# Cross-attention followed by a ternary-weight gated feed-forward, for 64 batches

A Trainium2 kernel in raw Bass, and a series of changes to it. Each change is traced through the code, then its result is given.

Each engine except sync runs its own `step` function, with eight unrolled steps, a hardware loop of eight steps per turn, and an unrolled tail that drains four lagging stages. Step i computes scores and softmax for batch i, attention values for i - 1, the output projection for i - 2, the gate and up products for i - 3 and the down product for i - 4. Inputs arrive in groups of four batches in two alternating slots, and the tensor engine works in eight PSUM banks that the scalar and vector engines empty. GpSimd normalises each group, adds the bias and forms the dequantisation scales. Ordering between engines is by counting semaphores, most of which rise once per batch, chunk or group and are awaited at computed counts.

## The inputs

The reference program's inputs, by name, type and shape:

~~~text
x: float32 [64, 128, 128]
ctx_768: float32 [64, 77, 96]
L0_xattn_Wq: float32 [128, 1024]
L0_xattn_Wk: float32 [96, 1024]
L0_xattn_Wv: float32 [96, 1024]
L0_xattn_Wo: float32 [1024, 128]
L0_xattn_bo: float32 [128]
L0_ffn_w_gate: float32 [512, 128]
L0_ffn_w_up: float32 [512, 128]
L0_ffn_w_down: float32 [128, 512]
~~~

## The kernel

This version passes the check below.

~~~python
from contextlib import ExitStack
import concourse.bass as bass
from concourse import mybir
F32 = mybir.dt.float32
F32R = mybir.dt.float32r
BF16 = mybir.dt.bfloat16
ALU = mybir.AluOpType
ACT = mybir.ActivationFunctionType
AX = mybir.AxisListType
BATCHES, TOKENS, DIM = 64, 128, 128
KEYS, CTX_DIM = 77, 96
HEADS, HEAD_DIM = 16, 64
HIDDEN = 512
INNER = HEADS * HEAD_DIM
KP = KEYS + 1
KROWS = 128
GROUP = 4
GROUPS = BATCHES // GROUP
UNROLL = 2 * GROUP
LAG = 4
OD = HEAD_DIM + 1
HC = 4
CHUNKS = HEADS // HC
EPS = 1e-5
QMAX = 127.0
TINY = 1e-5
ROUND = 1.5 * 2.0 ** 23
SCALE = HEAD_DIM ** -0.5
S_COLS = (6 * KP, 6 * KP, 4 * KP)
def later(i, n):
    return not isinstance(i, int) or i >= n
def runs(b):
    return not isinstance(b, int) or 0 <= b < BATCHES
def next_group(i):
    return not isinstance(i, int) or i < BATCHES - GROUP
def has_next(i):
    return not isinstance(i, int) or i < BATCHES - 1
def steps(eng, step):
    for i in range(UNROLL):
        step(i, i, i // GROUP, 0)
    with eng.Fori(1, BATCHES // UNROLL - 1) as turn:
        for j in range(UNROLL):
            step(turn * UNROLL + j, j, turn * 2 + j // GROUP, turn)
    for i in range(BATCHES - UNROLL, BATCHES + LAG):
        step(i, i % UNROLL, i // GROUP, i // UNROLL)
def build(nc, x_d, ctx_d, wq_d, wk_d, wv_d, wo_d, bo_d, wf_d, out_d):
    with ExitStack() as stack:
        def sb(name, shape, dt=F32):
            return stack.enter_context(nc.sbuf_tensor(name, shape, dt))
        def bank(name):
            return stack.enter_context(nc.psum_tensor(name, [128, 512], F32))
        def sem(name):
            return stack.enter_context(nc.semaphore(name))
        at_hi = sb("at_hi", [CTX_DIM, HEADS, DIM], F32R)
        at_lo = sb("at_lo", [CTX_DIM, HEADS, DIM], F32R)
        wv_hi = sb("wv_hi", [CTX_DIM, INNER], F32R)
        wv_lo = sb("wv_lo", [CTX_DIM, INNER], F32R)
        wo = sb("wo", [128, INNER // 128, DIM])
        bo = sb("bo", [128, DIM])
        tern = sb("tern", [128, 3, HIDDEN], BF16)
        ident = sb("ident", [128, 128])
        mean_ones = sb("mean_ones", [128, 128])
        minus_half = sb("minus_half", [128, GROUP])
        eps = sb("eps", [128, GROUP])
        wsum = sb("wsum", [128, 3])
        wmean = sb("wmean", [128, 3])
        wscale = sb("wscale", [128, 3])
        wdeq = sb("wdeq", [128, 3])
        x_in = sb("x_in", [128, 2, GROUP, DIM])
        xn = sb("xn", [128, 2, GROUP, DIM])
        xb = sb("xb", [128, 2, GROUP, DIM])
        ctx_in = sb("ctx_in", [CTX_DIM, 2, GROUP, KP])
        ctx_hi = sb("ctx_hi", [CTX_DIM, 2, GROUP, KP], F32R)
        ctx_lo = sb("ctx_lo", [CTX_DIM, 2, GROUP, KP], F32R)
        g_hi = sb("g_hi", [128, 2, GROUP, HEADS * KP], F32R)
        g_lo = sb("g_lo", [128, 2, GROUP, HEADS * KP], F32R)
        out_sb = sb("out_sb", [128, 2, GROUP, DIM])
        bst1 = sb("bst1", [128, 2, GROUP, 6])
        mv1 = sb("mv1", [128, 2, GROUP, 2])
        rstd1 = sb("rstd1", [128, 2, GROUP])
        xt_hi = sb("xt_hi", [128, 2, TOKENS], F32R)
        xt_lo = sb("xt_lo", [128, 2, TOKENS], F32R)
        rowmax = sb("rowmax", [128, 2, HEADS])
        prob = sb("prob", [128, 2, HEADS, KP])
        prob_t = sb("prob_t", [KROWS, HEADS, TOKENS])
        val = sb("val", [KROWS, 2, HEADS, OD])
        orcp = sb("orcp", [128, 2, HEADS])
        o_sb = sb("o_sb", [128, 2, INNER])
        ot_sb = sb("ot_sb", [128, INNER])
        x1 = sb("x1", [128, GROUP, DIM])
        bst2 = sb("bst2", [128, 2, 6])
        mv2 = sb("mv2", [128, 2, 2])
        rstd2 = sb("rstd2", [128, 2])
        x2n = sb("x2n", [128, DIM])
        xmax = sb("xmax", [128, 2])
        xstep = sb("xstep", [128, 2])
        xscale = sb("xscale", [128, 2])
        x2r = sb("x2r", [128, DIM])
        x2t = sb("x2t", [128, TOKENS], BF16)
        fdeq = sb("fdeq", [128, 2, 2])
        hdeq = sb("hdeq", [128, 2])
        hbuf = sb("hbuf", [128, 4, HIDDEN])
        th, gs, hh, hr = (hbuf[:, n, :] for n in range(4))
        hmax = sb("hmax", [128, 2])
        hstep = sb("hstep", [128, 2])
        hscale = sb("hscale", [128, 2])
        ddeq = sb("ddeq", [128, 2])
        ht = sb("ht", [128, HIDDEN], BF16)
        wq_raw = prob_t[0:HEAD_DIM, :, :]
        wk_raw = o_sb[0:HEAD_DIM, :, :].rearrange("p a n -> p (a n)")[:, 0:HEADS * CTX_DIM]\
            .rearrange("p (h d) -> p h d", h=HEADS)
        wv_raw = ot_sb[0:CTX_DIM, :]
        wf_raw = hbuf[:, 0:3, :]
        score_ps = stack.enter_context(nc.psum_tensor("score_ps", [128, 3, 512], F32))
        copy_ps = [bank("copy_ps0"), bank("copy_ps1")]
        vec_ps = [bank("vec_ps0"), bank("vec_ps1")]
        g_ps = bank("g_ps")
        COPY_USES = ["pt0", "pt1", "pt2", "pt3", "v0", "v1", "ot0", "ot1", "ht", "gate"]
        VEC_USES = ["o0", "o1", "o2", "o3", "x2t", "xnt", "y", "up", "down"]
        def copy_bank(use, j):
            return copy_ps[(COPY_USES.index(use) + j * len(COPY_USES)) % 2]
        def a_bank(c):
            return (copy_ps[0], copy_ps[1], vec_ps[1], g_ps)[c]
        def vec_bank(use, j):
            return vec_ps[(VEC_USES.index(use) + j * len(VEC_USES)) % 2]
        wq_loaded = sem("wq_loaded")
        wk_loaded = sem("wk_loaded")
        wv_loaded = sem("wv_loaded")
        wf_loaded = sem("wf_loaded")
        wo_loaded = sem("wo_loaded")
        bo_loaded = sem("bo_loaded")
        x_loaded = [sem("x_loaded0"), sem("x_loaded1")]
        ctx_loaded = [sem("ctx_loaded0"), sem("ctx_loaded1")]
        out_free = [sem("out_free0"), sem("out_free1")]
        consts = sem("consts")
        ident_ready = sem("ident_ready")
        padded = sem("padded")
        a_ready = sem("a_ready")
        at_hi_done = sem("at_hi_done")
        at_split = sem("at_split")
        wv_hi_done = sem("wv_hi_done")
        wv_split = sem("wv_split")
        wf_summed = sem("wf_summed")
        wmean_ready = sem("wmean_ready")
        wf_step = sem("wf_step")
        tern_ready = sem("tern_ready")
        s_ready = sem("s_ready")
        pt_ready = sem("pt_ready")
        v_ready = sem("v_ready")
        ot_ready = sem("ot_ready")
        ht_ready = sem("ht_ready")
        gate_ready = sem("gate_ready")
        up_ready = sem("up_ready")
        o_ready = sem("o_ready")
        x2t_ready = sem("x2t_ready")
        xnt_ready = sem("xnt_ready")
        y_ready = sem("y_ready")
        down_ready = sem("down_ready")
        g_ready = sem("g_ready")
        pt_copied = sem("pt_copied")
        v_copied = sem("v_copied")
        ot_copied = sem("ot_copied")
        ht_copied = sem("ht_copied")
        gate_tanh_done = sem("gate_tanh_done")
        h_rounded = sem("h_rounded")
        g_hi_done = sem("g_hi_done")
        exp_done = sem("exp_done")
        max_done = sem("max_done")
        s_shifted = sem("s_shifted")
        den_done = sem("den_done")
        o_scaled = sem("o_scaled")
        g_split = sem("g_split")
        gate_used = sem("gate_used")
        up_used = sem("up_used")
        hmax_done = sem("hmax_done")
        hstep_done = sem("hstep_done")
        hscale_done = sem("hscale_done")
        bst2_done = sem("bst2_done")
        mv2_done = sem("mv2_done")
        x2n_done = sem("x2n_done")
        xmax_done = sem("xmax_done")
        xstep_done = sem("xstep_done")
        xscale_done = sem("xscale_done")
        x2r_done = sem("x2r_done")
        x2t_copied = sem("x2t_copied")
        xt_hi_done = sem("xt_hi_done")
        xt_split = sem("xt_split")
        y_added = sem("y_added")
        down_added = sem("down_added")
        ctx_hi_done = sem("ctx_hi_done")
        ctx_split = sem("ctx_split")
        bst_seen = sem("bst_seen")
        bst1_done = sem("bst1_done")
        mv1_done = sem("mv1_done")
        var1_done = sem("var1_done")
        rstd1_done = sem("rstd1_done")
        xc_done = sem("xc_done")
        xn_done = sem("xn_done")
        xb_done = sem("xb_done")
        var2_done = sem("var2_done")
        rstd2_done = sem("rstd2_done")
        fdeq_done = sem("fdeq_done")
        hdeq_done = sem("hdeq_done")
        ddeq_done = sem("ddeq_done")
        block = stack.enter_context(nc.Block())
        @block.sync
        def _(sp):
            def load_group(g, p):
                sp.dma_start(x_in[:, p, :, :], x_d[:, bass.ds(g * GROUP, GROUP), :]).then_inc(x_loaded[p], 16)
                sp.dma_start(ctx_in[:, p, :, :], ctx_d[:, bass.ds(g * GROUP, GROUP), :]).then_inc(ctx_loaded[p], 16)
            def load_over(g, p):
                sp.wait_ge(xb_done, g - 1)
                sp.wait_ge(ctx_split, g - 1)
                load_group(g, p)
            def store_group(g, p):
                sp.wait_ge(down_added, g * GROUP + GROUP)
                sp.dma_start(out_d[:, bass.ds(g * GROUP, GROUP), :], out_sb[:, p, :, :]).then_inc(out_free[p], 16)
            for p in range(2):
                sp.sem_inc(out_free[p], 16)
            sp.dma_start(wq_raw, wq_d).then_inc(wq_loaded, 16)
            sp.dma_start(wk_raw, wk_d).then_inc(wk_loaded, 16)
            load_group(0, 0)
            sp.dma_start(wv_raw, wv_d).then_inc(wv_loaded, 16)
            sp.dma_start(bo[:, :], bo_d.broadcast_to([128, DIM])).then_inc(bo_loaded, 16)
            sp.dma_start(wf_raw, wf_d).then_inc(wf_loaded, 16)
            sp.dma_start(wo[:, :, :], wo_d).then_inc(wo_loaded, 16)
            load_group(1, 1)
            load_over(2, 0)
            load_over(3, 1)
            with sp.Fori(2, GROUPS // 2) as pair:
                for p in range(2):
                    load_over(pair * 2 + p, p)
                    store_group(pair * 2 + (p - 4), p)
            for g in range(GROUPS - 4, GROUPS):
                store_group(g, g % 2)
            for p in range(2):
                sp.wait_ge(out_free[p], 16 + 16 * GROUPS // 2)
        @block.gpsimd
        def _(pool):
            pool.memset(ident[:, :], 0.0).then_inc(consts, 1)
            pool.memset(mean_ones[:, :], 1.0 / (DIM * HIDDEN)).then_inc(consts, 1)
            pool.memset(minus_half[:, :], -0.5).then_inc(consts, 1)
            pool.memset(eps[:, :], EPS).then_inc(consts, 1)
            pool.wait_ge(consts, 4)
            pool.affine_select(out=ident[:, :], in_=ident[:, :], compare_op=ALU.not_equal, fill=1.0,
                               base=0, pattern=[[-1, 128]], channel_multiplier=1).then_inc(ident_ready, 1)
            def norm_group(g, p):
                pool.wait_ge(mv1_done, g * GROUP + GROUP)
                pool.tensor_tensor(rstd1[:, p, :], mv1[:, p, :, 1], eps[:, :], ALU.add).then_inc(var1_done, 1)
                pool.wait_ge(var1_done, g + 1)
                pool.tensor_tensor(rstd1[:, p, :], rstd1[:, p, :], minus_half[:, :], ALU.pow)\
                    .then_inc(rstd1_done, 1)
                pool.wait_ge(rstd1_done, g + 1)
                whole = [128, GROUP, DIM]
                pool.tensor_tensor(xn[:, p, :, :], x_in[:, p, :, :], mv1[:, p, :, 0:1].broadcast_to(whole),
                                   ALU.subtract).then_inc(xc_done, 1)
                pool.wait_ge(xc_done, g + 1)
                pool.tensor_tensor(xn[:, p, :, :], xn[:, p, :, :], rstd1[:, p, :].unsqueeze(2).broadcast_to(whole),
                                   ALU.mult).then_inc(xn_done, 1)
            def add_bias(p):
                pool.tensor_tensor(xb[:, p, :, :], x_in[:, p, :, :],
                                   bo[:, :].unsqueeze(1).broadcast_to([128, GROUP, DIM]), ALU.add)\
                    .then_inc(xb_done, 1)
            norm_group(0, 0)
            pool.memset(prob[:, :, :, :], 0.0).then_inc(padded, 1)
            pool.memset(val[:, :, :, :], 0.0).then_inc(padded, 1)
            pool.wait_ge(padded, 2)
            pool.memset(val[:, :, :, HEAD_DIM:OD], 1.0).then_inc(padded, 1)
            pool.wait_ge(a_ready, HEADS // HC)
            pool.memset(prob_t[:, :, :], 0.0).then_inc(padded, 1)
            pool.wait_ge(bo_loaded, 16)
            add_bias(0)
            def step(i, j, g, turn):
                k, p = j % GROUP, (j // GROUP) % 2
                b, q = i - 3, (j - 3) % 2
                if runs(b):
                    pool.wait_ge(mv2_done, b + 1)
                    pool.tensor_tensor(rstd2[:, q:q + 1], mv2[:, q, 1:2], eps[:, 0:1], ALU.add).then_inc(var2_done, 1)
                    pool.wait_ge(var2_done, b + 1)
                    pool.tensor_tensor(rstd2[:, q:q + 1], rstd2[:, q:q + 1], minus_half[:, 0:1], ALU.pow)\
                        .then_inc(rstd2_done, 1)
                if k == 0 and next_group(i):
                    norm_group(g + 1, 1 - p)
                if k == 2 and next_group(i):
                    if later(i, GROUP):
                        pool.wait_ge(y_added, i - 2)
                    add_bias(1 - p)
                if runs(b):
                    pool.wait_ge(xstep_done, b + 1)
                    if later(i, 5):
                        pool.wait_ge(up_used, b - 1)
                    pool.tensor_tensor(fdeq[:, q, :], wdeq[:, 0:2], xstep[:, q:q + 1].broadcast_to([128, 2]), ALU.mult)\
                        .then_inc(fdeq_done, 1)
                    pool.wait_ge(fdeq_done, b + 1)
                    pool.tensor_tensor(hdeq[:, q:q + 1], fdeq[:, q, 0:1], fdeq[:, q, 1:2], ALU.mult)\
                        .then_inc(hdeq_done, 1)
                b, q = i - 4, j % 2
                if runs(b):
                    pool.wait_ge(hstep_done, b + 1)
                    if later(i, 6):
                        pool.wait_ge(down_added, b - 1)
                    pool.tensor_tensor(ddeq[:, q:q + 1], wdeq[:, 2:3], hstep[:, q:q + 1], ALU.mult)\
                        .then_inc(ddeq_done, 1)
            steps(pool, step)
        @block.scalar
        def _(act):
            for c in range(HEADS // HC):
                act.wait_ge(a_ready, c + 1)
                act.activation(at_hi[:, c * HC:(c + 1) * HC, :], a_bank(c)[0:CTX_DIM, :]
                               .rearrange("p (h d) -> p h d", h=HC), ACT.Copy, scale=SCALE).then_inc(at_hi_done, 1)
            act.wait_ge(wv_loaded, 16)
            act.activation(wv_hi[:, :], wv_raw, ACT.Copy).then_inc(wv_hi_done, 1)
            act.wait_ge(padded, 4)
            def copy_g(n, p, h):
                act.wait_ge(g_ready, n + 1)
                act.activation(g_hi[:, p, :, h * KP:(h + 1) * KP], g_ps[:, 0:GROUP * KP]
                               .rearrange("p (b k) -> p b k", b=GROUP), ACT.Copy).then_inc(g_hi_done, 1)
            for h in range(HEADS):
                copy_g(h, 0, h)
            def step(i, j, g, turn):
                k, p = j % GROUP, (j // GROUP) % 2
                def copy_pt(c):
                    b = i - 1
                    if runs(b):
                        act.wait_ge(pt_ready, b * CHUNKS + c + 1)
                        act.activation(prob_t[0:KP, c * HC:(c + 1) * HC, :], copy_bank(f"pt{c}", j)[0:KP, :]
                                       .rearrange("p (h t) -> p h t", h=HC), ACT.Copy).then_inc(pt_copied, 1)
                def copy_next_g(n):
                    if next_group(i):
                        copy_g(i * GROUP + HEADS + n, 1 - p, k * HC + n)
                def copy_v(n):
                    if runs(i):
                        act.wait_ge(v_ready, i * 2 + n + 1)
                        act.activation(val[0:KP, j % 2, n * 8:(n + 1) * 8, 0:HEAD_DIM], copy_bank(f"v{n}", j)[0:KP, :]
                                       .rearrange("p (h d) -> p h d", d=HEAD_DIM), ACT.Copy).then_inc(v_copied, 1)
                def exp_scores(n, h0, h1):
                    if runs(i):
                        act.wait_ge(s_shifted, i * 2 + n + 1)
                        part = prob[:, j % 2, h0:h1, 0:KEYS]
                        act.activation(part, part, ACT.Exp).then_inc(exp_done, 1)
                copy_pt(0)
                copy_pt(1)
                copy_next_g(0)
                copy_pt(2)
                copy_next_g(1)
                copy_pt(3)
                if runs(i - 4):
                    q = j % 2
                    act.wait_ge(hscale_done, i - 3)
                    act.activation(hr, hh, ACT.Copy, scale=hscale[:, q:q + 1], bias=ROUND).then_inc(h_rounded, 1)
                copy_next_g(2)
                exp_scores(0, 0, 12)
                copy_v(0)
                exp_scores(1, 12, HEADS)
                copy_v(1)
                copy_next_g(3)
                if runs(i - 2):
                    for n in range(2):
                        act.wait_ge(ot_ready, (i - 2) * 2 + n + 1)
                        act.activation(ot_sb[:, n * 512:(n + 1) * 512], copy_bank(f"ot{n}", j)[:, :], ACT.Copy)\
                            .then_inc(ot_copied, 1)
                if runs(i - 4):
                    act.wait_ge(ht_ready, i - 3)
                    act.activation(ht[:, :], copy_bank("ht", j)[:, :], ACT.Copy, bias=-ROUND).then_inc(ht_copied, 1)
                if runs(i - 3):
                    q = (j - 3) % 2
                    act.wait_ge(gate_ready, i - 2)
                    act.wait_ge(fdeq_done, i - 2)
                    act.activation(th, copy_bank("gate", j)[:, :], ACT.Tanh, scale=fdeq[:, q, 0:1])\
                        .then_inc(gate_tanh_done, 1)
            steps(act, step)
        @block.vector
        def _(dve):
            def split_ctx(g, p, loads):
                dve.wait_ge(ctx_loaded[p], loads * 16)
                dve.tensor_copy(ctx_hi[:, p, :, :], ctx_in[:, p, :, :]).then_inc(ctx_hi_done, 1)
                dve.wait_ge(ctx_hi_done, g + 1)
                dve.tensor_tensor(ctx_lo[:, p, :, :], ctx_in[:, p, :, :], ctx_hi[:, p, :, :].bitcast(F32),
                                  ALU.subtract).then_inc(ctx_split, 1)
            def stats_group(g, p, loads):
                dve.wait_ge(x_loaded[p], loads * 16)
                for k in range(GROUP):
                    dve.bn_stats(bst1[:, p, k, :], x_in[:, p, k, :]).then_inc(bst1_done, 1)
                dve.wait_ge(bst1_done, g * GROUP + GROUP)
                dve.sem_inc(bst_seen, 1)
                for k in range(GROUP):
                    dve.bn_aggr(mv1[:, p, k, :], bst1[:, p, k, :]).then_inc(mv1_done, 1)
            def split_g(n, p, h):
                dve.wait_ge(g_hi_done, n + 1)
                lo, hi = (t[:, p, :, h * KP:(h + 1) * KP] for t in (g_lo, g_hi))
                dve.tensor_tensor(lo, g_ps[:, 0:GROUP * KP].rearrange("p (b k) -> p b k", b=GROUP),
                                  hi.bitcast(F32), ALU.subtract).then_inc(g_split, 1)
            def split_xt(b, use_bank, q):
                dve.wait_ge(xnt_ready, b + 1)
                dve.tensor_copy(xt_hi[:, q, :], use_bank[:, 0:TOKENS]).then_inc(xt_hi_done, 1)
                dve.wait_ge(xt_hi_done, b + 1)
                dve.tensor_tensor(xt_lo[:, q, :], use_bank[:, 0:TOKENS], xt_hi[:, q, :].bitcast(F32),
                                  ALU.subtract).then_inc(xt_split, 1)
            split_ctx(0, 0, 1)
            stats_group(0, 0, 1)
            for c in range(HEADS // HC):
                dve.wait_ge(at_hi_done, c + 1)
                hs = slice(c * HC, (c + 1) * HC)
                dve.scalar_tensor_tensor(at_lo[:, hs, :], a_bank(c)[0:CTX_DIM, :]
                                         .rearrange("p (h d) -> p h d", h=HC), SCALE,
                                         at_hi[:, hs, :].bitcast(F32), ALU.mult, ALU.subtract).then_inc(at_split, 1)
            dve.wait_ge(wv_hi_done, 1)
            dve.tensor_tensor(wv_lo[:, :], wv_raw, wv_hi[:, :].bitcast(F32), ALU.subtract).then_inc(wv_split, 1)
            split_xt(0, vec_bank("xnt", -1), 0)
            dve.wait_ge(wf_loaded, 16)
            dve.tensor_reduce(out=wsum[:, :], in_=wf_raw, axis=AX.X, op=ALU.add, apply_absolute_value=True)\
                .then_inc(wf_summed, 1)
            for h in range(HEADS):
                split_g(h, 0, h)
            dve.wait_ge(wmean_ready, 1)
            dve.tensor_scalar(wmean[:, :], vec_ps[1][:, 0:3], TINY, None, ALU.max).then_inc(wf_step, 1)
            dve.wait_ge(wf_step, 1)
            dve.reciprocal(wscale[:, :], wmean[:, :]).then_inc(wf_step, 1)
            dve.tensor_scalar(wdeq[:, 0:1], wmean[:, 0:1], 0.5, None, ALU.mult).then_inc(wf_step, 1)
            dve.tensor_copy(wdeq[:, 1:3], wmean[:, 1:3]).then_inc(wf_step, 1)
            dve.wait_ge(wf_step, 4)
            for a in range(3):
                dve.tensor_scalar(wf_raw[:, a, :], wf_raw[:, a, :], wscale[:, a:a + 1], ROUND,
                                  ALU.mult, ALU.add).then_inc(wf_step, 1)
            dve.wait_ge(wf_step, 7)
            dve.tensor_scalar(wf_raw, wf_raw, -ROUND, 1.0, ALU.add, ALU.min).then_inc(wf_step, 1)
            dve.wait_ge(wf_step, 8)
            dve.tensor_scalar(tern[:, :, :], wf_raw, -1.0, None, ALU.max).then_inc(tern_ready, 1)
            def step(i, j, g, turn):
                k, p, q = j % GROUP, (j // GROUP) % 2, j % 2
                def h_silu():
                    dve.wait_ge(gate_tanh_done, i - 3)
                    dve.scalar_tensor_tensor(gs, th, 1.0, copy_bank("gate", j - 1)[:, :],
                                             ALU.add, ALU.mult).then_inc(gate_used, 1)
                def h_times_up():
                    dve.wait_ge(gate_used, i - 3)
                    dve.wait_ge(up_ready, i - 3)
                    dve.wait_ge(hdeq_done, i - 3)
                    dve.scalar_tensor_tensor(hh, vec_bank("up", j - 1)[:, :], hdeq[:, q:q + 1], gs,
                                             ALU.mult, ALU.mult).then_inc(up_used, 1)
                def h_max():
                    dve.wait_ge(up_used, i - 3)
                    dve.tensor_reduce(out=hmax[:, q:q + 1], in_=hh, axis=AX.X, op=ALU.max,
                                      apply_absolute_value=True).then_inc(hmax_done, 1)
                def h_step():
                    dve.wait_ge(hmax_done, i - 3)
                    dve.tensor_scalar(hstep[:, q:q + 1], hmax[:, q:q + 1], TINY, 1.0 / QMAX,
                                      ALU.max, ALU.mult).then_inc(hstep_done, 1)
                def h_scale():
                    dve.wait_ge(hstep_done, i - 3)
                    dve.reciprocal(hscale[:, q:q + 1], hstep[:, q:q + 1]).then_inc(hscale_done, 1)
                r = (j - 3) % 2
                def x2_stats():
                    dve.wait_ge(y_added, i - 2)
                    dve.bn_stats(bst2[:, r, :], x1[:, (j - 3) % GROUP, :]).then_inc(bst2_done, 1)
                def x2_mean():
                    dve.wait_ge(bst2_done, i - 2)
                    dve.sem_inc(bst_seen, 1)
                    dve.bn_aggr(mv2[:, r, :], bst2[:, r, :]).then_inc(mv2_done, 1)
                def x2_norm():
                    dve.wait_ge(rstd2_done, i - 2)
                    dve.tensor_scalar(x2n[:, :], x1[:, (j - 3) % GROUP, :], mv2[:, r, 0:1], rstd2[:, r:r + 1],
                                      ALU.subtract, ALU.mult).then_inc(x2n_done, 1)
                def x2_max():
                    dve.wait_ge(x2n_done, i - 2)
                    dve.tensor_reduce(out=xmax[:, r:r + 1], in_=x2n[:, :], axis=AX.X, op=ALU.max,
                                      apply_absolute_value=True).then_inc(xmax_done, 1)
                def x2_step():
                    dve.wait_ge(xmax_done, i - 2)
                    dve.tensor_scalar(xstep[:, r:r + 1], xmax[:, r:r + 1], TINY, 1.0 / QMAX,
                                      ALU.max, ALU.mult).then_inc(xstep_done, 1)
                def x2_scale():
                    dve.wait_ge(xstep_done, i - 2)
                    dve.reciprocal(xscale[:, r:r + 1], xstep[:, r:r + 1]).then_inc(xscale_done, 1)
                def x2_round():
                    dve.wait_ge(xscale_done, i - 2)
                    dve.tensor_scalar(x2r[:, :], x2n[:, :], xscale[:, r:r + 1], ROUND,
                                      ALU.mult, ALU.add).then_inc(x2r_done, 1)
                def s_part(n):
                    if n == 0:
                        ps = score_ps[:, 0:2, 0:6 * KP].rearrange("p c (h k) -> p c h k", k=KP)[:, :, :, 0:KEYS]
                        mx = rowmax[:, q, 0:12].rearrange("p (c h) -> p c h", c=2)
                        pr = prob[:, q, 0:12, 0:KEYS].rearrange("p (c h) k -> p c h k", c=2)
                        return ps, mx, mx.unsqueeze(3).broadcast_to([128, 2, 6, KEYS]), pr
                    ps = score_ps[:, 2, 0:4 * KP].rearrange("p (h k) -> p h k", k=KP)[:, :, 0:KEYS]
                    mx = rowmax[:, q, 12:HEADS]
                    return ps, mx, mx.unsqueeze(2).broadcast_to([128, 4, KEYS]), prob[:, q, 12:HEADS, 0:KEYS]
                def s_max(n):
                    ps, mx, _, _ = s_part(n)
                    dve.wait_ge(s_ready, i * 2 + n + 1)
                    dve.tensor_reduce(out=mx, in_=ps, axis=AX.X, op=ALU.max).then_inc(max_done, 1)
                def s_shift(n):
                    ps, _, mx_b, pr = s_part(n)
                    dve.wait_ge(max_done, i * 2 + n + 1)
                    dve.tensor_tensor(pr, ps, mx_b, ALU.subtract).then_inc(s_shifted, 1)
                def o_den(c):
                    dve.wait_ge(o_ready, (i - 1) * CHUNKS + c + 1)
                    o = vec_bank(f"o{c}", j)[:, 0:HC * OD].rearrange("p (h d) -> p h d", d=OD)
                    dve.reciprocal(orcp[:, (j - 1) % 2, c * HC:(c + 1) * HC], o[:, :, HEAD_DIM]).then_inc(den_done, 1)
                def o_scale(c):
                    o = vec_bank(f"o{c}", j)[:, 0:HC * OD].rearrange("p (h d) -> p h d", d=OD)
                    dve.wait_ge(den_done, (i - 1) * CHUNKS + c + 1)
                    dve.tensor_tensor(o_sb[:, (j - 1) % 2, c * HC * HEAD_DIM:(c + 1) * HC * HEAD_DIM]
                                      .rearrange("p (h d) -> p h d", d=HEAD_DIM), o[:, :, 0:HEAD_DIM],
                                      orcp[:, (j - 1) % 2, c * HC:(c + 1) * HC].unsqueeze(2)
                                      .broadcast_to([128, HC, HEAD_DIM]), ALU.mult).then_inc(o_scaled, 1)
                def split_next_g(n):
                    if next_group(i):
                        split_g(i * GROUP + HEADS + n, 1 - p, k * HC + n)
                hidden, second, scores, values = runs(i - 4), runs(i - 3), runs(i), runs(i - 1)
                if k == 0 and next_group(i):
                    if later(i, 1):
                        dve.wait_ge(v_ready, i * 2)
                    split_ctx(g + 1, 1 - p, turn + j // GROUP + 1)
                if second:
                    x2_stats()
                if hidden:
                    h_silu()
                if second:
                    x2_mean()
                if hidden:
                    h_times_up()
                if scores:
                    s_max(0)
                    s_shift(0)
                if scores:
                    s_max(1)
                if second:
                    x2_norm()
                if scores:
                    s_shift(1)
                if hidden:
                    h_max()
                split_next_g(0)
                if second:
                    x2_max()
                if hidden:
                    h_step()
                if values:
                    o_den(0)
                if hidden:
                    h_scale()
                if values:
                    o_scale(0)
                if second:
                    x2_step()
                split_next_g(1)
                if second:
                    x2_scale()
                if values:
                    o_den(1)
                if second:
                    x2_round()
                if values:
                    o_scale(1)
                split_next_g(2)
                if values:
                    o_den(2)
                if k == 0 and next_group(i):
                    stats_group(g + 1, 1 - p, turn + j // GROUP + 1)
                if values:
                    o_scale(2)
                    o_den(3)
                    o_scale(3)
                split_next_g(3)
                if second:
                    dve.wait_ge(x2t_ready, i - 2)
                    dve.tensor_scalar(x2t[:, :], vec_bank("x2t", j)[:, 0:TOKENS], -ROUND, None, ALU.add)\
                        .then_inc(x2t_copied, 1)
                if has_next(i):
                    split_xt(i + 1, vec_bank("xnt", j), (j + 1) % 2)
                if runs(i - 2):
                    dve.wait_ge(y_ready, i - 1)
                    dve.wait_ge(xb_done, turn * 2 + (j - 2) // GROUP + 1)
                    dve.tensor_tensor(x1[:, (j - 2) % GROUP, :], vec_bank("y", j)[:, 0:DIM],
                                      xb[:, ((j - 2) // GROUP) % 2, (j - 2) % GROUP, :], ALU.add)\
                        .then_inc(y_added, 1)
                if hidden:
                    dve.wait_ge(down_ready, i - 3)
                    dve.wait_ge(ddeq_done, i - 3)
                    if k == 0:
                        dve.wait_ge(out_free[1 - p], (turn + j // GROUP) * 16)
                    dve.scalar_tensor_tensor(out_sb[:, 1 - p, k, :], vec_bank("down", j)[:, 0:DIM], ddeq[:, q:q + 1],
                                             x1[:, k, :], ALU.mult, ALU.add).then_inc(down_added, 1)
            steps(dve, step)
        @block.tensor
        def _(pe):
            pe.wait_ge(wq_loaded, 16)
            pe.wait_ge(wk_loaded, 16)
            for c in range(HEADS // HC):
                for n in range(HC):
                    h = c * HC + n
                    last = pe.matmul(a_bank(c)[0:CTX_DIM, n * DIM:(n + 1) * DIM], wk_raw[:, h, :], wq_raw[:, h, :],
                                     start=True, stop=True)
                last.then_inc(a_ready, 1)
            def transpose_xn(b, p, k, bank_):
                pe.transpose(bank_[:, 0:TOKENS], xn[:, p, k, :], ident[:, :]).then_inc(xnt_ready, 1)
            def make_g(n, p, h):
                if later(n, 1):
                    pe.wait_ge(g_split, n)
                out = g_ps[:, 0:GROUP * KP]
                hi, lo = (t[:, p, :, :].rearrange("p b k -> p (b k)") for t in (ctx_hi, ctx_lo))
                pe.matmul(out, at_hi[:, h, :], hi, start=True, stop=False)
                pe.matmul(out, at_hi[:, h, :], lo, start=False, stop=False)
                pe.matmul(out, at_lo[:, h, :], hi, start=False, stop=True).then_inc(g_ready, 1)
            pe.wait_ge(ident_ready, 1)
            pe.wait_ge(xn_done, 1)
            transpose_xn(0, 0, 0, vec_bank("xnt", -1))
            pe.wait_ge(ctx_split, 1)
            pe.wait_ge(at_split, HEADS // HC)
            for h in range(HEADS):
                make_g(h, 0, h)
            pe.wait_ge(wf_summed, 1)
            pe.matmul(vec_ps[1][:, 0:3], mean_ones[:, :], wsum[:, :], start=True, stop=True).then_inc(wmean_ready, 1)
            pe.wait_ge(wv_split, 1)
            pe.wait_ge(wf_step, 1)
            def step(i, j, g, turn):
                k, p, q = j % GROUP, (j // GROUP) % 2, j % 2
                def copy_free(use):
                    b = i - 1
                    if use in ("pt2", "pt3", "v0", "v1") and runs(b):
                        pe.wait_ge(pt_copied, b * CHUNKS + {"pt2": 1, "pt3": 2, "v0": 3, "v1": 4}[use])
                    elif use in ("ot0", "ot1") and runs(i):
                        pe.wait_ge(v_copied, i * 2 + {"ot0": 1, "ot1": 2}[use])
                    elif use in ("ot0", "ot1") and runs(b):
                        pe.wait_ge(pt_copied, b * CHUNKS + {"ot0": 3, "ot1": 4}[use])
                    elif use in ("ht", "gate") and runs(i - 2):
                        pe.wait_ge(ot_copied, (i - 2) * 2 + {"ht": 1, "gate": 2}[use])
                    elif use in ("pt0", "ot0", "ht") and later(i, 5):
                        pe.wait_ge(ht_copied, i - 4)
                    elif use in ("pt1", "ot1", "gate") and later(i, 4):
                        pe.wait_ge(gate_used, i - 3)
                def transpose_p(c):
                    b = i - 1
                    if runs(b):
                        copy_free(f"pt{c}")
                        pe.wait_ge(exp_done, b * 2 + (1 if c < 3 else 2))
                        for n in range(HC):
                            last = pe.transpose(copy_bank(f"pt{c}", j)[0:KP, n * TOKENS:(n + 1) * TOKENS],
                                                prob[:, (j - 1) % 2, c * HC + n, :], ident[:, :])
                        last.then_inc(pt_ready, 1)
                def values(c):
                    b = i - 1
                    if runs(b):
                        if c >= 2:
                            pe.wait_ge(o_scaled, b * CHUNKS + c - 1)
                        elif c == 0 and later(i, 4):
                            pe.wait_ge(up_used, i - 3)
                        elif c == 0:
                            pe.wait_ge(xt_split, i + 1)
                        elif later(i, 5):
                            pe.wait_ge(down_added, i - 4)
                        elif later(i, 3):
                            pe.wait_ge(y_added, i - 2)
                        elif later(i, 2):
                            pe.wait_ge(o_scaled, (i - 2) * CHUNKS + 3)
                        pe.wait_ge(pt_copied, b * CHUNKS + c + 1)
                        pe.wait_ge(v_copied, b * 2 + (1 if c < 2 else 2))
                        for n in range(HC):
                            h = c * HC + n
                            last = pe.matmul(vec_bank(f"o{c}", j)[:, n * OD:(n + 1) * OD], prob_t[:, h, :],
                                             val[:, (j - 1) % 2, h, :], start=True, stop=True)
                        last.then_inc(o_ready, 1)
                def make_next_g(n):
                    if next_group(i):
                        if n == 0:
                            pe.wait_ge(ctx_split, g + 2)
                        make_g(i * GROUP + HEADS + n, 1 - p, k * HC + n)
                def make_v(n):
                    if runs(i):
                        copy_free(f"v{n}")
                        out = copy_bank(f"v{n}", j)[0:KP, :]
                        hi, lo = (t[:, p, k, :] for t in (ctx_hi, ctx_lo))
                        cols = slice(n * 512, (n + 1) * 512)
                        pe.matmul(out, hi, wv_hi[:, cols], start=True, stop=False)
                        pe.matmul(out, hi, wv_lo[:, cols], start=False, stop=False)
                        pe.matmul(out, lo, wv_hi[:, cols], start=False, stop=True).then_inc(v_ready, 1)
                if runs(i):
                    pe.wait_ge(xt_split, i + 1)
                    pe.wait_ge(g_split, g * HEADS + HEADS)
                    if later(i, 1):
                        pe.wait_ge(s_shifted, i * 2)
                    at = 0
                    for c, cols in enumerate(S_COLS):
                        out = score_ps[:, c, 0:cols]
                        hi, lo = (t[:, p, k, at:at + cols] for t in (g_hi, g_lo))
                        pe.matmul(out, xt_hi[:, q, :], hi, start=True, stop=False)
                        pe.matmul(out, xt_hi[:, q, :], lo, start=False, stop=False)
                        last = pe.matmul(out, xt_lo[:, q, :], hi, start=False, stop=True)
                        if c > 0:
                            last.then_inc(s_ready, 1)
                        at += cols
                transpose_p(0)
                transpose_p(1)
                make_next_g(0)
                values(0)
                transpose_p(2)
                values(1)
                make_next_g(1)
                transpose_p(3)
                values(2)
                make_next_g(2)
                make_v(0)
                values(3)
                make_v(1)
                make_next_g(3)
                if runs(i - 2):
                    pe.wait_ge(o_scaled, (i - 2) * CHUNKS + 4)
                    for n in range(2):
                        copy_free(f"ot{n}")
                        for m in range(4):
                            c = n * 4 + m
                            last = pe.transpose(copy_bank(f"ot{n}", j)[:, m * TOKENS:(m + 1) * TOKENS],
                                                o_sb[:, q, c * 128:(c + 1) * 128], ident[:, :])
                        last.then_inc(ot_ready, 1)
                if runs(i - 3):
                    if runs(i - 1):
                        pe.wait_ge(o_scaled, (i - 1) * CHUNKS + 3)
                    else:
                        pe.wait_ge(up_used, i - 3)
                    pe.wait_ge(x2r_done, i - 2)
                    pe.transpose(vec_bank("x2t", j)[:, 0:TOKENS], x2r[:, :], ident[:, :]).then_inc(x2t_ready, 1)
                if has_next(i):
                    if later(i, 1):
                        pe.wait_ge(o_scaled, (i - 1) * CHUNKS + 4)
                    pe.wait_ge(xn_done, turn * 2 + (j + 1) // GROUP + 1)
                    transpose_xn(i + 1, ((j + 1) // GROUP) % 2, (j + 1) % GROUP, vec_bank("xnt", j))
                if runs(i - 4):
                    copy_free("ht")
                    pe.wait_ge(h_rounded, i - 3)
                    for m in range(4):
                        last = pe.transpose(copy_bank("ht", j)[:, m * TOKENS:(m + 1) * TOKENS],
                                            hr[:, m * 128:(m + 1) * 128], ident[:, :])
                    last.then_inc(ht_ready, 1)
                if runs(i - 2):
                    if runs(i - 3):
                        pe.wait_ge(x2t_copied, i - 2)
                    if not later(i, 3):
                        pe.wait_ge(wo_loaded, 16)
                    pe.wait_ge(ot_copied, (i - 2) * 2 + 2)
                    for c in range(INNER // 128):
                        last = pe.matmul(vec_bank("y", j)[:, 0:DIM], ot_sb[:, c * 128:(c + 1) * 128], wo[:, c, :],
                                         start=(c == 0), stop=(c == INNER // 128 - 1))
                    last.then_inc(y_ready, 1)
                if runs(i - 3):
                    if not later(i, 4):
                        pe.wait_ge(tern_ready, 1)
                    pe.wait_ge(x2t_copied, i - 2)
                    copy_free("gate")
                    pe.matmul(copy_bank("gate", j)[:, :], x2t[:, :], tern[:, 0, :], start=True, stop=True)\
                        .then_inc(gate_ready, 1)
                    if has_next(i):
                        pe.wait_ge(xt_split, i + 2)
                    elif runs(i - 1):
                        pe.wait_ge(o_scaled, (i - 1) * CHUNKS + 4)
                    else:
                        pe.wait_ge(down_added, i - 4)
                    pe.matmul(vec_bank("up", j)[:, :], x2t[:, :], tern[:, 1, :], start=True, stop=True)\
                        .then_inc(up_ready, 1)
                if runs(i - 4):
                    if runs(i - 2):
                        pe.wait_ge(y_added, i - 1)
                    elif runs(i - 3):
                        pe.wait_ge(x2t_copied, i - 2)
                    else:
                        pe.wait_ge(up_used, i - 3)
                    pe.wait_ge(ht_copied, i - 3)
                    for m in range(4):
                        last = pe.matmul(vec_bank("down", j)[:, 0:DIM], ht[:, m * 128:(m + 1) * 128],
                                         tern[:, 2, m * 128:(m + 1) * 128], start=(m == 0), stop=(m == 3))
                    last.then_inc(down_ready, 1)
            steps(pe, step)
def kernel(x, ctx_768, L0_xattn_Wq, L0_xattn_Wk, L0_xattn_Wv, L0_xattn_Wo, L0_xattn_bo,
           L0_ffn_w_gate, L0_ffn_w_up, L0_ffn_w_down):
    import numpy as np
    from concourse import bacc
    from concourse.bass_utils import run_bass_kernel_spmd
    def arr(a):
        return np.asarray(a)
    ctx = np.zeros((CTX_DIM, BATCHES, KP), np.float32)
    ctx[:, :, :KEYS] = arr(ctx_768).transpose(2, 0, 1)
    arrays = {
        "x": arr(x).transpose(1, 0, 2),
        "ctx": ctx,
        "wq": arr(L0_xattn_Wq).reshape(DIM, HEADS, HEAD_DIM).transpose(2, 1, 0),
        "wk": arr(L0_xattn_Wk).reshape(CTX_DIM, HEADS, HEAD_DIM).transpose(2, 1, 0),
        "wv": arr(L0_xattn_Wv),
        "wo": arr(L0_xattn_Wo).reshape(INNER // 128, 128, DIM).transpose(1, 0, 2),
        "bo": arr(L0_xattn_bo).reshape(1, DIM),
        "wf": np.stack([arr(L0_ffn_w_gate).T, arr(L0_ffn_w_up).T,
                        arr(L0_ffn_w_down).T.reshape(HIDDEN // 128, 128, DIM).transpose(1, 0, 2)
                        .reshape(128, HIDDEN)], axis=1),
    }
    arrays = {name: np.ascontiguousarray(a) for name, a in arrays.items()}
    nc = bacc.Bacc("TRN2", target_bir_lowering=False, num_devices=1)
    ins = [nc.dram_tensor(f"{name}_dram", a.shape, F32, kind="ExternalInput").ap() for name, a in arrays.items()]
    out = nc.dram_tensor("out_dram", (128, BATCHES, DIM), F32, kind="ExternalOutput").ap()
    build(nc, *ins, out)
    done = run_bass_kernel_spmd(nc, [{f"{name}_dram": a for name, a in arrays.items()}], core_ids=[0])
    return np.ascontiguousarray(done.results[0]["out_dram"].transpose(1, 0, 2))
~~~

## The check

Each version is built for the chip and then run in the instruction-level simulator with its race detector on. The run must end, and the outputs must be finite and agree with the reference within bounds. A version can fail by a data race (a PSUM bank conflict among them), a semaphore race, a deadlock, NaN or inf, wrong values, a read of memory that it has not written, or a refusal by the build. The simulator fills memory that was never written with NaN and refuses most reads of bytes that still belong to an earlier tile.

## Change 1, to the kernel above

~~~diff
--- before.py
+++ after.py
@@ -13,7 +13,7 @@
 HIDDEN = 512
 INNER = HEADS * HEAD_DIM
 KP = KEYS + 1
-KROWS = 128
+KROWS = 96
 GROUP = 4
 GROUPS = BATCHES // GROUP
 UNROLL = 2 * GROUP
~~~

The change lowers `KROWS` from 128 to 96, so `prob_t` and `val` have 96 partitions and the matmuls in `values` contract over 96 rows. Two things are to be checked: whether the rows of `prob_t` and `val` from `KP` up to `KROWS` are written and add nothing to the products, and whether the `wq_raw` view still lies inside `prob_t`.

`pool.memset(val[:, :, :, :], 0.0)` and `pool.memset(prob_t[:, :, :], 0.0)` take their extents from the tensors, so they fill all 96 rows; column 64 of `val` then becomes 1.0. `copy_pt` and `copy_v` write rows 0 to 77 only, behind `act.wait_ge(padded, 4)`. Rows 78 to 95 therefore pair 0 in `prob_t` with 0 or 1 in `val` and add 0.

Row 77 is the padding key. `prob` is zeroed whole, and `s_shift` and `exp_scores` write only `0:KEYS`, so column 77 transposes to a zero row. The sum over 96 rows equals the sum over 77 keys. A 96-row contraction is also what `make_g` issues, since `CTX_DIM` is 96.

`wq_raw` is `prob_t[0:HEAD_DIM, :, :]`, rows 0 to 63, which lie inside 96; each row still holds 16 × 128 elements. Its readers are the `a_bank` matmuls behind `wq_loaded`, and the memset of `prob_t` waits for `a_ready` at 4, the last chunk. The view is filled, read and released within the smaller tensor.

Verdict: it passes the check.

Result: the version passed the check.

## Change 2, on top of change 1

~~~diff
--- before.py
+++ after.py
@@ -65,7 +65,7 @@
         wsum = sb("wsum", [128, 3])
         wmean = sb("wmean", [128, 3])
         wscale = sb("wscale", [128, 3])
-        wdeq = sb("wdeq", [128, 3])
+        wdeq = sb("wdeq", [128, 4])
         x_in = sb("x_in", [128, 2, GROUP, DIM])
         xn = sb("xn", [128, 2, GROUP, DIM])
         xb = sb("xb", [128, 2, GROUP, DIM])
@@ -97,10 +97,9 @@
         xscale = sb("xscale", [128, 2])
         x2r = sb("x2r", [128, DIM])
         x2t = sb("x2t", [128, TOKENS], BF16)
-        fdeq = sb("fdeq", [128, 2, 2])
-        hdeq = sb("hdeq", [128, 2])
+        fdeq = sb("fdeq", [128, 2, 3])
         hbuf = sb("hbuf", [128, 4, HIDDEN])
-        th, gs, hh, hr = (hbuf[:, n, :] for n in range(4))
+        sig, gs, hh, hr = (hbuf[:, n, :] for n in range(4))
         hmax = sb("hmax", [128, 2])
         hstep = sb("hstep", [128, 2])
         hscale = sb("hscale", [128, 2])
@@ -161,7 +160,7 @@
         v_copied = sem("v_copied")
         ot_copied = sem("ot_copied")
         ht_copied = sem("ht_copied")
-        gate_tanh_done = sem("gate_tanh_done")
+        gate_exp_done = sem("gate_exp_done")
         h_rounded = sem("h_rounded")
         g_hi_done = sem("g_hi_done")
         exp_done = sem("exp_done")
@@ -170,6 +169,8 @@
         den_done = sem("den_done")
         o_scaled = sem("o_scaled")
         g_split = sem("g_split")
+        eg1_done = sem("eg1_done")
+        sig_done = sem("sig_done")
         gate_used = sem("gate_used")
         up_used = sem("up_used")
         hmax_done = sem("hmax_done")
@@ -200,7 +201,6 @@
         var2_done = sem("var2_done")
         rstd2_done = sem("rstd2_done")
         fdeq_done = sem("fdeq_done")
-        hdeq_done = sem("hdeq_done")
         ddeq_done = sem("ddeq_done")
         block = stack.enter_context(nc.Block())
         @block.sync
@@ -289,17 +289,14 @@
                     pool.wait_ge(xstep_done, b + 1)
                     if later(i, 5):
                         pool.wait_ge(up_used, b - 1)
-                    pool.tensor_tensor(fdeq[:, q, :], wdeq[:, 0:2], xstep[:, q:q + 1].broadcast_to([128, 2]), ALU.mult)\
+                    pool.tensor_tensor(fdeq[:, q, :], wdeq[:, 0:3], xstep[:, q:q + 1].broadcast_to([128, 3]), ALU.mult)\
                         .then_inc(fdeq_done, 1)
-                    pool.wait_ge(fdeq_done, b + 1)
-                    pool.tensor_tensor(hdeq[:, q:q + 1], fdeq[:, q, 0:1], fdeq[:, q, 1:2], ALU.mult)\
-                        .then_inc(hdeq_done, 1)
                 b, q = i - 4, j % 2
                 if runs(b):
                     pool.wait_ge(hstep_done, b + 1)
                     if later(i, 6):
                         pool.wait_ge(down_added, b - 1)
-                    pool.tensor_tensor(ddeq[:, q:q + 1], wdeq[:, 2:3], hstep[:, q:q + 1], ALU.mult)\
+                    pool.tensor_tensor(ddeq[:, q:q + 1], wdeq[:, 3:4], hstep[:, q:q + 1], ALU.mult)\
                         .then_inc(ddeq_done, 1)
             steps(pool, step)
         @block.scalar
@@ -366,8 +363,8 @@
                     q = (j - 3) % 2
                     act.wait_ge(gate_ready, i - 2)
                     act.wait_ge(fdeq_done, i - 2)
-                    act.activation(th, copy_bank("gate", j)[:, :], ACT.Tanh, scale=fdeq[:, q, 0:1])\
-                        .then_inc(gate_tanh_done, 1)
+                    act.activation(sig, copy_bank("gate", j)[:, :], ACT.Exp, scale=fdeq[:, q, 0:1])\
+                        .then_inc(gate_exp_done, 1)
             steps(act, step)
         @block.vector
         def _(dve):
@@ -416,8 +413,8 @@
             dve.tensor_scalar(wmean[:, :], vec_ps[1][:, 0:3], TINY, None, ALU.max).then_inc(wf_step, 1)
             dve.wait_ge(wf_step, 1)
             dve.reciprocal(wscale[:, :], wmean[:, :]).then_inc(wf_step, 1)
-            dve.tensor_scalar(wdeq[:, 0:1], wmean[:, 0:1], 0.5, None, ALU.mult).then_inc(wf_step, 1)
-            dve.tensor_copy(wdeq[:, 1:3], wmean[:, 1:3]).then_inc(wf_step, 1)
+            dve.tensor_scalar(wdeq[:, 0:1], wmean[:, 0:1], -1.0, None, ALU.mult).then_inc(wf_step, 1)
+            dve.tensor_copy(wdeq[:, 1:4], wmean[:, :]).then_inc(wf_step, 1)
             dve.wait_ge(wf_step, 4)
             for a in range(3):
                 dve.tensor_scalar(wf_raw[:, a, :], wf_raw[:, a, :], wscale[:, a:a + 1], ROUND,
@@ -428,15 +425,20 @@
             dve.tensor_scalar(tern[:, :, :], wf_raw, -1.0, None, ALU.max).then_inc(tern_ready, 1)
             def step(i, j, g, turn):
                 k, p, q = j % GROUP, (j // GROUP) % 2, j % 2
+                def h_sigmoid():
+                    dve.wait_ge(gate_exp_done, i - 3)
+                    dve.tensor_scalar(sig, sig, 1.0, None, ALU.add).then_inc(eg1_done, 1)
+                def h_reciprocal():
+                    dve.wait_ge(eg1_done, i - 3)
+                    dve.reciprocal(sig, sig).then_inc(sig_done, 1)
                 def h_silu():
-                    dve.wait_ge(gate_tanh_done, i - 3)
-                    dve.scalar_tensor_tensor(gs, th, 1.0, copy_bank("gate", j - 1)[:, :],
-                                             ALU.add, ALU.mult).then_inc(gate_used, 1)
+                    dve.wait_ge(sig_done, i - 3)
+                    dve.scalar_tensor_tensor(gs, copy_bank("gate", j - 1)[:, :], fdeq[:, q, 1:2], sig,
+                                             ALU.mult, ALU.mult).then_inc(gate_used, 1)
                 def h_times_up():
                     dve.wait_ge(gate_used, i - 3)
                     dve.wait_ge(up_ready, i - 3)
-                    dve.wait_ge(hdeq_done, i - 3)
-                    dve.scalar_tensor_tensor(hh, vec_bank("up", j - 1)[:, :], hdeq[:, q:q + 1], gs,
+                    dve.scalar_tensor_tensor(hh, vec_bank("up", j - 1)[:, :], fdeq[:, q, 2:3], gs,
                                              ALU.mult, ALU.mult).then_inc(up_used, 1)
                 def h_max():
                     dve.wait_ge(up_used, i - 3)
@@ -512,17 +514,22 @@
                     if later(i, 1):
                         dve.wait_ge(v_ready, i * 2)
                     split_ctx(g + 1, 1 - p, turn + j // GROUP + 1)
+                if hidden:
+                    h_sigmoid()
                 if second:
                     x2_stats()
                 if hidden:
-                    h_silu()
+                    h_reciprocal()
                 if second:
                     x2_mean()
+                if scores:
+                    s_max(0)
+                if hidden:
+                    h_silu()
+                if scores:
+                    s_shift(0)
                 if hidden:
                     h_times_up()
-                if scores:
-                    s_max(0)
-                    s_shift(0)
                 if scores:
                     s_max(1)
                 if second:
~~~

The change computes the gate's SiLU from `ACT.Exp`, an add and a reciprocal instead of `ACT.Tanh`, widens `wdeq` and `fdeq`, drops `hdeq`, and interleaves the new vector steps with the score steps. Two things are to be checked: whether `fdeq[:, q, 1:3]` holds its batch's scales until `h_times_up` has read them, and whether the reordered vector steps wait on nothing that itself waits on them.

GpSimd writes `fdeq[:, q, :]` for batch b in its step b + 3 and raises `fdeq_done` to b + 1. The scalar engine waits for that count before `ACT.Exp`, and `h_sigmoid` waits on `gate_exp_done`, so `h_silu` and `h_times_up` in vector step b + 4 read columns 1 and 2 after the write. The slot's next writer is batch b + 2, behind `pool.wait_ge(up_used, b - 1)`, where the code's `b` is b + 2: the count b + 1 means `h_times_up` of batch b has finished.

In vector step i, `h_sigmoid` waits on `gate_exp_done` at i - 3, raised by the last scalar instruction of step i - 1. `s_max(0)`, now ahead of `h_silu`, waits on `s_ready` from the score matmuls that open tensor step i. These wait on `xt_split`, `g_split` and `s_shifted` counts reached by the end of vector step i - 1.

The tensor waits that need this step's `h_silu` and `h_times_up`, in `copy_free("pt1")` and `values(0)`, come after those matmuls. The in-place passes over `sig` are chained by `eg1_done` and `sig_done`, so no circle forms.

Verdict: it passes the check.

Result: the version passed the check.

## Change 3, on top of change 2

~~~diff
--- before.py
+++ after.py
@@ -190,12 +190,10 @@
         down_added = sem("down_added")
         ctx_hi_done = sem("ctx_hi_done")
         ctx_split = sem("ctx_split")
-        bst_seen = sem("bst_seen")
         bst1_done = sem("bst1_done")
         mv1_done = sem("mv1_done")
         var1_done = sem("var1_done")
         rstd1_done = sem("rstd1_done")
-        xc_done = sem("xc_done")
         xn_done = sem("xn_done")
         xb_done = sem("xb_done")
         var2_done = sem("var2_done")
@@ -240,23 +238,19 @@
             pool.memset(ident[:, :], 0.0).then_inc(consts, 1)
             pool.memset(mean_ones[:, :], 1.0 / (DIM * HIDDEN)).then_inc(consts, 1)
             pool.memset(minus_half[:, :], -0.5).then_inc(consts, 1)
-            pool.memset(eps[:, :], EPS).then_inc(consts, 1)
-            pool.wait_ge(consts, 4)
+            pool.wait_ge(consts, 3)
             pool.affine_select(out=ident[:, :], in_=ident[:, :], compare_op=ALU.not_equal, fill=1.0,
                                base=0, pattern=[[-1, 128]], channel_multiplier=1).then_inc(ident_ready, 1)
             def norm_group(g, p):
                 pool.wait_ge(mv1_done, g * GROUP + GROUP)
-                pool.tensor_tensor(rstd1[:, p, :], mv1[:, p, :, 1], eps[:, :], ALU.add).then_inc(var1_done, 1)
+                pool.tensor_scalar(rstd1[:, p, :], mv1[:, p, :, 1], EPS, None, ALU.add).then_inc(var1_done, 1)
                 pool.wait_ge(var1_done, g + 1)
                 pool.tensor_tensor(rstd1[:, p, :], rstd1[:, p, :], minus_half[:, :], ALU.pow)\
                     .then_inc(rstd1_done, 1)
                 pool.wait_ge(rstd1_done, g + 1)
-                whole = [128, GROUP, DIM]
-                pool.tensor_tensor(xn[:, p, :, :], x_in[:, p, :, :], mv1[:, p, :, 0:1].broadcast_to(whole),
-                                   ALU.subtract).then_inc(xc_done, 1)
-                pool.wait_ge(xc_done, g + 1)
-                pool.tensor_tensor(xn[:, p, :, :], xn[:, p, :, :], rstd1[:, p, :].unsqueeze(2).broadcast_to(whole),
-                                   ALU.mult).then_inc(xn_done, 1)
+                for k in range(GROUP):
+                    pool.tensor_scalar(xn[:, p, k, :], x_in[:, p, k, :], mv1[:, p, k, 0:1],
+                                       rstd1[:, p, k:k + 1], ALU.subtract, ALU.mult).then_inc(xn_done, 1)
             def add_bias(p):
                 pool.tensor_tensor(xb[:, p, :, :], x_in[:, p, :, :],
                                    bo[:, :].unsqueeze(1).broadcast_to([128, GROUP, DIM]), ALU.add)\
@@ -275,7 +269,7 @@
                 b, q = i - 3, (j - 3) % 2
                 if runs(b):
                     pool.wait_ge(mv2_done, b + 1)
-                    pool.tensor_tensor(rstd2[:, q:q + 1], mv2[:, q, 1:2], eps[:, 0:1], ALU.add).then_inc(var2_done, 1)
+                    pool.tensor_scalar(rstd2[:, q:q + 1], mv2[:, q, 1:2], EPS, None, ALU.add).then_inc(var2_done, 1)
                     pool.wait_ge(var2_done, b + 1)
                     pool.tensor_tensor(rstd2[:, q:q + 1], rstd2[:, q:q + 1], minus_half[:, 0:1], ALU.pow)\
                         .then_inc(rstd2_done, 1)
@@ -289,14 +283,14 @@
                     pool.wait_ge(xstep_done, b + 1)
                     if later(i, 5):
                         pool.wait_ge(up_used, b - 1)
-                    pool.tensor_tensor(fdeq[:, q, :], wdeq[:, 0:3], xstep[:, q:q + 1].broadcast_to([128, 3]), ALU.mult)\
+                    pool.tensor_scalar(fdeq[:, q, :], wdeq[:, 0:3], xstep[:, q:q + 1], None, ALU.mult)\
                         .then_inc(fdeq_done, 1)
                 b, q = i - 4, j % 2
                 if runs(b):
                     pool.wait_ge(hstep_done, b + 1)
                     if later(i, 6):
                         pool.wait_ge(down_added, b - 1)
-                    pool.tensor_tensor(ddeq[:, q:q + 1], wdeq[:, 3:4], hstep[:, q:q + 1], ALU.mult)\
+                    pool.tensor_scalar(ddeq[:, q:q + 1], wdeq[:, 3:4], hstep[:, q:q + 1], None, ALU.mult)\
                         .then_inc(ddeq_done, 1)
             steps(pool, step)
         @block.scalar
@@ -378,9 +372,8 @@
                 dve.wait_ge(x_loaded[p], loads * 16)
                 for k in range(GROUP):
                     dve.bn_stats(bst1[:, p, k, :], x_in[:, p, k, :]).then_inc(bst1_done, 1)
-                dve.wait_ge(bst1_done, g * GROUP + GROUP)
-                dve.sem_inc(bst_seen, 1)
                 for k in range(GROUP):
+                    dve.wait_ge(bst1_done, g * GROUP + k + 1)
                     dve.bn_aggr(mv1[:, p, k, :], bst1[:, p, k, :]).then_inc(mv1_done, 1)
             def split_g(n, p, h):
                 dve.wait_ge(g_hi_done, n + 1)
@@ -457,7 +450,6 @@
                     dve.bn_stats(bst2[:, r, :], x1[:, (j - 3) % GROUP, :]).then_inc(bst2_done, 1)
                 def x2_mean():
                     dve.wait_ge(bst2_done, i - 2)
-                    dve.sem_inc(bst_seen, 1)
                     dve.bn_aggr(mv2[:, r, :], bst2[:, r, :]).then_inc(mv2_done, 1)
                 def x2_norm():
                     dve.wait_ge(rstd2_done, i - 2)
@@ -730,7 +722,7 @@
                 if has_next(i):
                     if later(i, 1):
                         pe.wait_ge(o_scaled, (i - 1) * CHUNKS + 4)
-                    pe.wait_ge(xn_done, turn * 2 + (j + 1) // GROUP + 1)
+                    pe.wait_ge(xn_done, i + 2)
                     transpose_xn(i + 1, ((j + 1) // GROUP) % 2, (j + 1) % GROUP, vec_bank("xnt", j))
                 if runs(i - 4):
                     copy_free("ht")
~~~

The change moves GpSimd's normalisation and scale arithmetic, except the `ALU.pow` calls, to `tensor_scalar`, increments `xn_done` once per batch, drops the `eps` memset, `xc_done` and `bst_seen`, and waits before each `bn_aggr` in `stats_group`. Two things are to be checked: whether each tensor-engine wait on `xn_done` covers the `xn` slice transposed next, and whether every `bn_aggr` is ordered after the `bn_stats` it reads without `bst_seen`.

GpSimd's four calls per group raise `xn_done` in batch order, because each Pool core takes its instructions in turn; batch b brings the count to b + 1. `transpose_xn(i + 1, ...)` now follows `pe.wait_ge(xn_done, i + 2)`, exactly the increment of batch i + 1, and the prologue's `pe.wait_ge(xn_done, 1)` is that of batch 0. The last transpose, batch 63 in step 62, asks for 64, which is 16 groups of 4.

`stats_group` issues four `bn_stats`, and `bn_aggr` k follows `dve.wait_ge(bst1_done, g * GROUP + k + 1)`, the count its own `bn_stats` makes. The Trainium skill's "VectorE: DVE Perf Modes" says the DRAIN after each op does not make a read after a write on this engine safe, and names a semaphore as one cure; this wait supplies it. `x2_mean` waits for `bst2_done` at i - 2, the increment of batch i - 3, directly before its `bn_aggr`. No engine waits on `bst_seen`, so the two removed `sem_inc` calls released nothing.

Both variance additions take `EPS` as an immediate, and the three remaining memsets bring `consts` to the 3 that `pool.wait_ge(consts, 3)` asks for.

Verdict: it passes the check.

Result: the version passed the check.
